# Transformer block: attention, output projection, layer norms and GELU feed-forward

A Trainium2 kernel in raw Bass for eight cores, and a series of changes to it. Each change is traced through the code, then its result is given.

Eight cores each compute 1024 rows of one of four sequences: sixteen-head attention, the output projection with its residual, a layer norm, a GELU feed-forward and a second layer norm. Each engine runs its own stream: the tensor engine sums into eight PSUM banks, the scalar engine applies scales, Exp, Gelu and Sqrt, the vector engine does adds and statistics, gpsimd loads weights as bf16 slabs, and sync moves residual rows and results. During one head's attention steps the tensor engine also works through the next head's K and Q projections and blocks of V as filler. The second feed-forward matmul makes four passes of sixteen slabs over eight row tiles, one bank per tile, and its last pass runs slabs 8 to 15 together for each row tile. The buffers `H`, `X` and `W` are reused many times, and explicit semaphore counts are what orders one engine against another.

## The inputs

The reference program's inputs, by name, type and shape, before any split over the cores:

~~~text
L0_attn_x: float32 [4, 2048, 2048]
L0_attn_Wq: float32 [2048, 2048]
L0_attn_bq: float32 [2048]
L0_attn_Wk: float32 [2048, 2048]
L0_attn_bk: float32 [2048]
L0_attn_Wv: float32 [2048, 2048]
L0_attn_bv: float32 [2048]
L0_attn_Wo: float32 [2048, 2048]
L0_attn_bo: float32 [2048]
L0_attn_spiral_weight: float32 [16]
L0_attn_helix_rotation: float32 [2048]
L0_ffn_proj1: float32 [8192, 2048]
L0_ffn_proj1_bias: float32 [8192]
L0_ffn_proj2: float32 [2048, 8192]
L0_ffn_proj2_bias: float32 [2048]
L0_ffn_gate_w: float32 [2048, 8]
~~~

## The kernel

This version passes the check below. Parts that the changes do not touch are left out, as marked.

~~~python
import contextlib
import math
import numpy as np
import ml_dtypes
import concourse.bass as bass
import concourse.mybir as mybir
from concourse.bass_utils import run_bass_kernel_spmd
F32 = mybir.dt.float32
BF16 = mybir.dt.bfloat16
AF = mybir.ActivationFunctionType
ALU = mybir.AluOpType
AX = mybir.AxisListType
BF = ml_dtypes.bfloat16
PI = math.pi
RSQRT_DH = 1.0 / math.sqrt(128.0)
EPS = 1e-5
NRING = 6
G_P2 = 64
def ring(n):
    return n % NRING
def ring_full(n):
    return 16 * (n // NRING + 1)
def jobs(h):
    return 10 if h < 13 else 6 if h < 15 else 0
def per_step(h):
    return 10 if h < 13 else 8
def norm_step(h):
    return 12 if h < 13 else 13
def turn(h, tc):
    return 18 * h - (h > 0) + tc + (h > 0 and tc > 2) + (h < 15 and tc > norm_step(h))
TR_BANKS = [(6, 7), (0, 1), (2, 3), (6, 7), (2, 3), (6, 7), (2, 3), (1, 3)]
def build():
    nc = bass.Bass("TRN2", target_bir_lowering=False)
    xtc = nc.dram_tensor("xtc", [16, 128, 2048], F32, kind="ExternalInput").ap()
    xn = nc.dram_tensor("xn", [1024, 2048], F32, kind="ExternalInput").ap()
    wqt = nc.dram_tensor("wqt", [16, 128, 2048], F32, kind="ExternalInput").ap()
    wkt = nc.dram_tensor("wkt", [16, 128, 2048], F32, kind="ExternalInput").ap()
    wvc = nc.dram_tensor("wvc", [16, 128, 2048], F32, kind="ExternalInput").ap()
    won = nc.dram_tensor("won", [16, 128, 2048], F32, kind="ExternalInput").ap()
    p1t = nc.dram_tensor("p1t", [64, 128, 2048], F32, kind="ExternalInput").ap()
    p2n = nc.dram_tensor("p2n", [4, 16, 128, 2048], F32, kind="ExternalInput").ap()
    bvr = nc.dram_tensor("bvr", [1, 2048], F32, kind="ExternalInput").ap()
    bor = nc.dram_tensor("bor", [1, 2048], F32, kind="ExternalInput").ap()
    b2r = nc.dram_tensor("b2r", [1, 2048], F32, kind="ExternalInput").ap()
    b1b = nc.dram_tensor("b1b", [128, 64], F32, kind="ExternalInput").ap()
    consts = nc.dram_tensor("consts", [128, 72], F32, kind="ExternalInput").ap()
    ident = nc.dram_tensor("ident", [128, 128], BF16, kind="ExternalInput").ap()
    xbo_scr = nc.dram_tensor("xbo_scr", [1024, 2048], F32, kind="Internal").ap()
    x1_scr = nc.dram_tensor("x1_scr", [1024, 2048], F32, kind="Internal").ap()
    r2_scr = nc.dram_tensor("r2_scr", [1024, 512], F32, kind="Internal").ap()
    out = nc.dram_tensor("out", [1024, 2048], F32, kind="ExternalOutput").ap()
    with contextlib.ExitStack() as ctx:
        def sbuf(name, shape, dt, **kw):
            return ctx.enter_context(nc.sbuf_tensor(name, shape, dt, **kw))
        def sem(name):
            return ctx.enter_context(nc.semaphore(name))
        H = sbuf("H", [128, 65536], BF16, is_transpose_dest=True)
        X = sbuf("X", [128, 16384], BF16)
        W = sbuf("W", [128, NRING * 2048], BF16)
        wslab = [W[:, i * 2048:(i + 1) * 2048] for i in range(NRING)]
        b2_bc = sbuf("b2_bc", [128, 2048], F32)
        bo_bc = sbuf("bo_bc", [128, 2048], F32)
        ident_sb = sbuf("ident_sb", [128, 128], BF16)
        ln_st = [sbuf(f"ln_st{i}", [128, 24], F32) for i in range(8)]
        ln_mv = [sbuf(f"ln_mv{i}", [128, 2], F32) for i in range(8)]
        ln_cols = sbuf("ln_cols", [128, 24], F32)
        ln_sd, ln_rs, ln_nm = [[ln_cols[:, k * 8 + i:k * 8 + i + 1] for i in range(8)]
                               for k in range(3)]
        eps_sb = sbuf("eps_sb", [128, 1], F32)
        pool_a = [H[:, 49152 + i * 1024:49152 + (i + 1) * 1024] for i in range(16)]
# ... lines 71 to 73 left out
        acc = X[:, 9216:11264].bitcast(F32)
        rec = X[:, 11264:13312].bitcast(F32)
        avraw = X[:, 13312:15360].bitcast(F32)
        rec15 = H[:, 28672:30720].bitcast(F32)
        avraw15 = H[:, 30720:32768].bitcast(F32)
        sq_q = X[:, 15360:16384]
        wk = [wslab[0], H[:, 63488:65536]]
        hl = b2_bc[:, 0:1024].bitcast(BF16)
        bv_bc = [b2_bc[:, 1024 + i * 512:1536 + i * 512] for i in range(2)]
        wo_sb = ([H[:, 32768 + i * 2048:32768 + (i + 1) * 2048] for i in range(4)]
                 + wslab[2:6] + [H[:, i * 2048:(i + 1) * 2048] for i in range(8)])
        xb = [H[:, 16384 + i * 4096:20480 + i * 4096].bitcast(F32) for i in range(3)]
        x1bf = [H[:, 40960 + i * 2048:40960 + (i + 1) * 2048] for i in range(2)]
        hid = [H[:, i * 1024:(i + 1) * 1024] for i in range(64)]
        x1ld = [bo_bc[:, i * 512:(i + 1) * 512] for i in range(4)]
        r2a = [X[:, 8192 + i * 1024:9216 + i * 1024].bitcast(F32) for i in range(8)]
        p2_late = [H[:, 16384 + i * 2048:16384 + (i + 1) * 2048] for i in range(4)]
        r2 = [[H[:, i * 1024:(i + 1) * 1024].bitcast(F32) for i in range(8)],
              [X[:, i * 1024:(i + 1) * 1024].bitcast(F32) for i in range(8)],
              [X[:, 8192 + i * 1024:9216 + i * 1024].bitcast(F32) for i in range(8)],
              [H[:, 8192 + i * 1024:9216 + i * 1024].bitcast(F32) for i in range(8)]]
        consts_sb = sbuf("consts_sb", [128, 72], F32)
        helix_sb, bq2_sb, bk2_sb, spiral_bc = [consts_sb[:, i * 16:(i + 1) * 16]
                                               for i in range(4)]
        pick8_sb = consts_sb[:, 64:72]
        t_a = sbuf("t_a", [128, 16], F32)
        t_b = sbuf("t_b", [128, 16], F32)
# ... lines 101 to 119 left out
        ps = ctx.enter_context(nc.psum_tensor("ps", [128, 4096], F32))
# ... lines 121 to 124 left out
        s_bo = sem("s_bo")
        s_bv = [sem("s_bv0"), sem("s_bv1")]
        s_b2 = sem("s_b2")
        s_x = [sem(f"s_x{i}") for i in range(16)]
        s_xp = [sem("s_xp0"), sem("s_xp1")]
        s_xbo = [sem("s_xbo0"), sem("s_xbo1")]
        s_wk = [sem("s_wk0"), sem("s_wk1")]
        s_wq = sem("s_wq")
        s_wv = [sem(f"s_wv{i}") for i in range(4)]
        s_w = [sem(f"s_w{i}") for i in range(NRING)]
        s_wo = [sem(f"s_wo{i}") for i in range(16)]
        s_wl = [sem(f"s_wl{i}") for i in range(4)]
        s_xb = [sem(f"s_xb{i}") for i in range(3)]
        s_x1w = [sem(f"s_x1w{i}") for i in range(3)]
        s_x1r = [sem(f"s_x1r{i}") for i in range(4)]
        s_r2w = sem("s_r2w")
        s_r2r = sem("s_r2r")
        s_out = sem("s_out")
        pe_k, pe_q, pe_v = sem("pe_k"), sem("pe_q"), sem("pe_v")
        pe_nsum, pe_nall = sem("pe_nsum"), sem("pe_nall")
        pe_sc, pe_av, pe_den = sem("pe_sc"), sem("pe_av"), sem("pe_den")
        pe_wo, pe_tr = sem("pe_wo"), sem("pe_tr")
        pe_f1, pe_p2, pe_f2 = sem("pe_f1"), sem("pe_p2"), sem("pe_f2")
        a_trig, a_k, a_q = sem("a_trig"), sem("a_k"), sem("a_q")
        a_ksq, a_qsq, a_exp = sem("a_ksq"), sem("a_qsq"), sem("a_exp")
        a_av, a_den = sem("a_av"), sem("a_den")
        a_sd1, a_x1 = sem("a_sd1"), sem("a_x1")
        a_xt, a_gelu, a_sd2 = sem("a_xt"), sem("a_gelu"), sem("a_sd2")
        a_out = sem("a_out")
        d_trig, d_const, d_v = sem("d_trig"), sem("d_const"), sem("d_v")
        d_nsel, d_nprod = sem("d_nsel"), sem("d_nprod")
# ... lines 156 to 161 left out
        g_out = sem("g_out")
        def x_t(c, i):
            return H[:, c * 8192 + i * 512:c * 8192 + (i + 1) * 512]
        def v_blk(c, b):
            o = 32768 + (c % 2) * 8192 + b * 512
            return H[:, o:o + 512]
        def half(i, n=1024):
            return slice(i * n, (i + 1) * n)
        block = ctx.enter_context(nc.Block())
        @block.sync
        def _(e):
            e.dma_start(out=consts_sb[:], in_=consts[:]).then_inc(s_bias, 16)
            def load_bv(c):
                e.dma_start(out=bv_bc[c % 2],
                            in_=bvr[:, half(c, 512)].to_broadcast([128, 512]),
                            ).then_inc(s_bv[c % 2], 16)
# ... lines 178 to 225 left out
            def x1_load(n):
                p, s = divmod(n, 8)
                e.dma_start(out=x1ld[n % 4],
                            in_=x1_scr[s * 128:(s + 1) * 128, half(p, 512)],
                            ).then_inc(s_x1r[n % 4], 16)
            for n in range(4):
                x1_load(n)
            for n in range(24):
                e.wait_ge(d_r2, n + 1)
                x1_load(n + 4)
                if n < 8:
                    e.dma_start(out=r2_scr[n * 128:(n + 1) * 128, :],
                                in_=r2a[n]).then_inc(s_r2w, 16)
            e.wait_ge(s_r2w, 128)
            e.wait_ge(pe_p2, 50)
            for s in range(8):
                e.dma_start(out=r2[0][s], in_=r2_scr[s * 128:(s + 1) * 128, :],
                            ).then_inc(s_r2r, 16)
            for s in range(8):
                rows = slice(s * 128, (s + 1) * 128)
                if s < 4:
                    e.wait_ge(d_r2, 25 + s)
                    x1_load(28 + s)
                e.wait_ge(d_out, s + 1)
                e.dma_start(out=out[rows, 1536:2048], in_=r2[3][s]).then_inc(s_out, 16)
                e.wait_ge(a_out, 2 * s + 1)
                e.dma_start(out=out[rows, 0:512], in_=r2[0][s]).then_inc(s_out, 16)
                e.wait_ge(g_out, s + 1)
                e.dma_start(out=out[rows, 1024:1536], in_=r2[2][s]).then_inc(s_out, 16)
                e.wait_ge(a_out, 2 * s + 2)
                e.dma_start(out=out[rows, 512:1024], in_=r2[1][s]).then_inc(s_out, 16)
            e.wait_ge(s_out, 512)
        @block.gpsimd
        def _(e):
            def load(dst, src, done):
                e.dma_start(out=dst, in_=src, max_dma_last_dim=8192).then_inc(done, 16)
            load(wk[0], wkt[0], s_wk[0])
            for g in range(4):
                load(H[:, half(g, 2048)], xtc[g], s_x[g])
                load(wslab[2 + g], wvc[g], s_wv[g])
            load(wslab[1], wqt[0], s_wq)
            for i in range(4, 16):
                load(H[:, half(i, 2048)], xtc[i], s_x[i])
            load(wk[1], wkt[1], s_wk[1])
            for h in range(16):
                if h < 15:
                    if h < 14:
                        e.wait_ge(pe_k, 4 * (h + 1))
                        load(wk[h % 2], wkt[h + 2], s_wk[h % 2])
                    e.wait_ge(pe_q, 2 * (h + 1))
                    load(wslab[1], wqt[h + 1], s_wq)
                e.wait_ge(d_nprod, h + 1)
                e.tensor_tensor(nroot[:], nprod[:], half_sb[:], ALU.pow).then_inc(g_root, 1)
                e.wait_ge(g_root, h + 1)
                e.tensor_single_scalar(neg_b[:, h:h + 1], nroot[:], -1.0,
                                       ALU.mult).then_inc(g_negb, 1)
                if h % 4 == 1 and h < 12:
                    e.wait_ge(pe_v, 4 * h + 12)
# ... lines 284 to 293 left out
                if h == 14:
                    e.wait_ge(pe_k, 64)
                    e.wait_ge(pe_q, 32)
                    for d in range(8, 12):
# ... lines 298 to 300 left out
            def slab(n, src):
                load(wslab[ring(n)], src, s_w[ring(n)])
# ... lines 303 to 310 left out
            for n in range(60):
                if n < 6:
                    e.wait_ge(pe_f1, 59 + n)
                else:
                    e.wait_ge(pe_p2, n - 5)
                slab(G_P2 + n, p2n[n // 16][n % 16])
            e.wait_ge(pe_p2, 54)
            for i in range(4):
                e.dma_start(out=p2_late[i], in_=p2n[3][12 + i],
                            max_dma_last_dim=8192).then_inc(s_wl[i], 16)
            for s in range(8):
                e.wait_ge(d_nm2, s + 1)
                e.tensor_scalar(r2[2][s], r2[2][s], ln_rs[s][:], ln_nm[s][:],
                                ALU.mult, ALU.add).then_inc(g_out, 1)
        @block.tensor
        def _(t):
            def k_mm(h, c, i, b):
                return t.matmul(bank[b], wk[h % 2][:, half(i, 128)], x_t(c, i),
                                start=(i == 0), stop=(i == 15))
            def q_mm(c, i, b):
                return t.matmul(bank[b], wslab[1][:, half(i, 128)], x_t(c, i),
                                start=(i == 0), stop=(i == 15))
            def v_mm(blk, i, b):
                return t.matmul(bank[b], x_t(blk // 4, i)[:, half(blk % 4, 128)],
                                wslab[2 + i // 4][:, half(i % 4, 512)],
                                start=(i == 0), stop=(i == 15))
            def norm_sums(h, dst):
                t.wait_ge(a_ksq, 2 * (h + 1))
                t.wait_ge(a_qsq, h + 1)
                for c in range(4):
                    t.matmul(dst[32 * c:32 * c + 32, 0:512], ones_sq_sb[:, 0:32],
                             hl[:, half(c, 512)], start=True, stop=True)
                for c in range(2):
                    ins = t.matmul(dst[64 * c:64 * c + 64, 512:1024],
                                   ones_sq_sb[:, 0:64], sq_q[:, half(c, 512)],
                                   start=True, stop=True)
                ins.then_inc(pe_nsum, 1)
            def norm_all(h, dst):
                t.wait_ge(d_nsel, h + 1)
                t.matmul(dst[:, 0:8], onesf_sb[:], nsel[:], start=True,
                         stop=True).then_inc(pe_nall, 1)
            for g in range(4):
                t.wait_ge(s_x[g], 16)
                if g == 0:
                    t.wait_ge(s_wk[0], 16)
                for i in range(4 * g, 4 * g + 4):
                    ins = k_mm(0, 0, i, 0)
                if g == 3:
                    ins.then_inc(pe_k, 1)
                t.wait_ge(s_wv[g], 16)
                for b in range(4):
                    for i in range(4 * g, 4 * g + 4):
                        ins = v_mm(b, i, 2 + b)
                    if g == 3:
                        ins.then_inc(pe_v, 1)
            t.wait_ge(s_wq, 16)
            for i in range(16):
                ins = q_mm(0, i, 1)
            ins.then_inc(pe_q, 1)
            for g in range(4):
                t.wait_ge(s_x[4 + g], 16)
                for i in range(4 * g, 4 * g + 4):
                    ins = k_mm(0, 1, i, 6)
                if g == 3:
                    ins.then_inc(pe_k, 1)
                for i in range(4 * g, 4 * g + 4):
                    ins = q_mm(1, i, 7)
                if g == 3:
                    ins.then_inc(pe_q, 1)
# ... lines 380 to 389 left out
                    if g == 3:
                        ins.then_inc(pe_v, 1)
            def k_job(c, b):
                for i in range(16):
                    if i % 4 == 0:
                        t.wait_ge(s_x[4 * c + i // 4], 16)
                    ins = k_mm(0, c, i, b)
                ins.then_inc(pe_k, 1)
            def v_job(blk, b, i0=0, i1=16):
                for i in range(i0, i1):
                    ins = v_mm(blk, i, b)
                if i1 == 16:
                    ins.then_inc(pe_v, 1)
# ... lines 403 to 416 left out
            def filler(h, u):
                j, i = divmod(u, 16)
                b = 6 + j % 2
                if i == 0:
                    if j < 2:
                        if h == 0:
                            t.wait_ge((a_k, a_q)[j], 2)
                        elif h <= 13:
                            t.wait_ge(d_v, 4 * h + 11 + j)
                        else:
                            t.wait_ge(a_q, 2 * h + 1 + j)
                    elif j < 6:
                        t.wait_ge(a_k, 4 * (h + 1) + j - 1)
                    elif j < 8:
                        t.wait_ge(a_q, 2 * (h + 1) + j - 5)
                    else:
                        t.wait_ge(d_v, 4 * h + j + 5)
                if u == 0:
                    t.wait_ge(s_wk[(h + 1) % 2], 16 * ((h + 1) // 2 + 1))
                if u == 64:
                    t.wait_ge(s_wq, 16 * (h + 2))
                if j == 6 and h % 4 == 1 and i % 4 == 0:
                    t.wait_ge(s_wv[i // 4], 16 * (h // 4 + 2))
                if j < 4:
                    ins = k_mm(h + 1, j, i, b)
                elif j < 6:
                    ins = q_mm(j - 4, i, b)
                else:
                    ins = v_mm((12 + 4 * h + j - 6) % 16, i, b)
                if i == 15:
                    ins.then_inc(pe_k if j < 4 else pe_q if j < 6 else pe_v, 1)
            def fill(h, u0, u1):
                for u in range(u0, min(u1, 16 * jobs(h))):
                    filler(h, u)
            def p_v(n):
                h, tc = divmod(n, 16)
                t.wait_ge(a_exp, n + 1)
                if tc == 0 and h > 0:
                    t.wait_ge(a_av, h)
                if h % 4 == 0 and tc in (0, 12, 13, 14, 15):
                    t.wait_ge(d_v, 4 * h + max(12, tc + 1))
                for sc in range(2):
                    ins = t.matmul(bank[4 + sc], v_blk(h // 4, tc)[:, half(h % 4, 128)],
                                   pbuf[n % 3][:, half(sc, 512)],
                                   start=(tc == 0), stop=(tc == 15))
                ins.then_inc(pe_av, 1)
            def denom(h, dst):
                t.wait_ge(d_hl, h + 1)
                for sc in range(2):
                    for part in range(2):
                        ins = t.matmul(dst[:, half(sc, 512)], ones_sq_sb[:],
                                       hl[:, half(2 * part + sc, 512)],
                                       start=(part == 0), stop=(part == 1))
                ins.then_inc(pe_den, 1)
            def wo_ready(d):
                t.wait_ge(s_wo[d], 16)
                t.wait_ge(d_norm, d + 1)
            def wo_mm(s, d, c):
                ins = t.matmul(bank[s * 4 + c], pool_a[d][:, half(s, 128)],
                               wo_sb[d][:, half(c, 512)], start=(d == 0), stop=(d == 15))
                if d == 15:
                    ins.then_inc(pe_wo, 1)
            for h in range(16):
                t.wait_ge(a_k, 4 * (h + 1))
                t.wait_ge(a_q, 2 * (h + 1))
                for tc in range(16):
# ... lines 483 to 510 left out
                    if tc == norm_step(h) + 1 and h < 15:
                        norm_all(h + 1, pair[(k + 1) % 2])
                    u = per_step(h) * tc
                    fill(h, u, u + per_step(h) // 2)
                    if n == 0:
                        norm_all(0, pair[1])
                    if (h == 14 and tc >= 13) or (h == 15 and 2 <= tc < 13):
                        if h == 14:
                            t.wait_ge(a_q, 32)
                        d = tc - 13 if h == 14 else tc + 1
                        wo_ready(d)
                        for c in (2, 3):
                            wo_mm(1, d, c)
                    if n == 255:
                        t.wait_ge(a_exp, 255)
                        for d in range(3):
                            for c in (0, 1):
                                wo_mm(0, d, c)
                    if n > 0:
                        p_v(n - 1)
# ... lines 531 to 535 left out
            def transposes(s):
                t.wait_ge(d_x1bf, s + 1)
                for k in range(2):
                    dst = bank[TR_BANKS[s][k]].bitcast(BF16)
                    for i in range(8):
                        c = (k * 8 + i) * 128
                        ins = t.transpose(dst[:, i * 128:(i + 1) * 128],
                                          x1bf[s % 2][:, c:c + 128], ident_sb[:])
                    ins.then_inc(pe_tr, 1)
# ... lines 545 to 588 left out
            def f1(ho, c, b):
                for i in range(16):
                    ins = t.matmul(bank[b], wslab[ring(ho)][:, half(i, 128)],
                                   X[:, i * 1024 + c * 512:i * 1024 + (c + 1) * 512],
                                   start=(i == 0), stop=(i == 15))
                return ins
# ... lines 595 to 608 left out
            for ho in range(4, 64):
                b0 = 2 * (ho % 4)
                t.wait_ge(s_w[ring(ho)], ring_full(ho))
                t.wait_ge(a_gelu, ho - 3)
                for i in range(16):
# ... lines 614 to 618 left out
            for p in range(4):
                groups = ([[2 * i, 2 * i + 1] for i in range(8)] if p < 3 else
                          [[2 * i, 2 * i + 1] for i in range(4)] + [list(range(8, 16))])
                for slabs in groups:
                    for s in range(8):
                        if slabs[0] == 0:
                            if p == 0:
                                if s % 2 == 0:
                                    t.wait_ge(a_gelu, 61 + s // 2)
                            else:
                                t.wait_ge(d_r2, 8 * (p - 1) + s + 1)
                        for sl in slabs:
                            g = G_P2 + p * 16 + sl
                            if s == 0:
                                if p == 3 and sl >= 12:
                                    t.wait_ge(s_wl[sl - 12], 16)
                                else:
                                    t.wait_ge(s_w[ring(g)], ring_full(g))
                            w = p2_late[sl - 12] if p == 3 and sl >= 12 else wslab[ring(g)]
                            for i in range(4):
                                k = sl * 4 + i
                                ins = t.matmul(bank[s], hid[k][:, half(s, 128)],
                                               w[:, half(i, 512)],
                                               start=(k == 0), stop=(k == 63))
                            if s == 7:
                                ins.then_inc(pe_p2, 1)
                            elif sl == 15:
                                ins.then_inc(pe_f2, 1)
        @block.scalar
        def _(a):
            a.wait_ge(d_trig, 1)
            a.activation(out=sinv[:], in_=w_sb[:], func=AF.Sin)
            a.drain()
            a.activation(out=cosv[:], in_=cw_sb[:], func=AF.Sin).then_inc(a_trig, 1)
            a.activation(out=warm[:], in_=eps_sb[:], func=AF.Exp)
            a.wait_ge(d_const, 1)
            def k_out(h, c):
                a.wait_ge(pe_k, 4 * h + c + 1)
                a.activation(out=kbuf[h % 2][:, half(c, 512)], in_=k_from(h, c),
                             func=AF.Identity, scale=sinv[:, h:h + 1],
                             bias=bks[:, h:h + 1]).then_inc(a_k, 1)
            def q_out(h, c):
                a.wait_ge(pe_q, 2 * h + c + 1)
                a.activation(out=qbuf[h % 2][:, half(c, 512)], in_=q_from(h, c),
                             func=AF.Identity, scale=qsc[:, h:h + 1],
                             bias=bqs[:, h:h + 1]).then_inc(a_q, 1)
            def k_from(h, c):
                return bank[(0, 6, 4, 4)[c]] if h == 0 else bank[6 + c % 2]
            def q_from(h, c):
                return bank[(1, 7)[c]] if h == 0 else bank[6 + c % 2]
            def k_square(h, i):
                a.wait_ge(a_k, 4 * h + 2 * i + 2)
                a.activation(out=hl[:, half(i)], in_=kbuf[h % 2][:, half(i)],
                             func=AF.Square).then_inc(a_ksq, 1)
            def q_square(h):
                a.wait_ge(a_q, 2 * h + 2)
                a.activation(out=sq_q, in_=qbuf[h % 2],
                             func=AF.Square).then_inc(a_qsq, 1)
            def p_v_out(h):
                a.wait_ge(pe_av, 16 * (h + 1))
                if 0 < h < 15:
                    a.wait_ge(d_norm, h)
                a.activation(out=avraw if h < 15 else avraw15, in_=ps_av, func=AF.Copy).then_inc(a_av, 1)
            def denom_out(h, src):
                a.wait_ge(pe_den, h + 1)
                a.activation(out=rec if h < 15 else rec15, in_=src, func=AF.Copy).then_inc(a_den, 1)
            k_out(0, 0)
            q_out(0, 0)
# ... lines 687 to 693 left out
            for h in range(16):
                for tc in range(16):
# ... lines 696 to 702 left out
                    a.activation(out=pbuf[n % 3], in_=pair[turn(h, tc) % 2], func=AF.Exp,
                                 bias=neg_b[:, h:h + 1]).then_inc(a_exp, 1)
                    if tc == 0 and h > 0:
                        p_v_out(h - 1)
# ... lines 707 to 723 left out
            def xt_copy(s):
                for k in range(2):
                    a.wait_ge(pe_tr, 2 * s + k + 1)
                    a.activation(
                        out=X[:, k * 8192:(k + 1) * 8192].rearrange(
                            "p (i c) -> p i c", c=1024)[:, :, half(s, 128)],
                        in_=bank[TR_BANKS[s][k]].bitcast(BF16).rearrange(
                            "p (i c) -> p i c", c=128),
                        func=AF.Copy).then_inc(a_xt, 1)
            for s in range(8):
                if s > 1:
                    xt_copy(s - 1)
                a.wait_ge(d_mv1, s + 1)
                a.activation(out=ln_sd[s][:], in_=ln_mv[s][:, 1:2], func=AF.Sqrt,
                             bias=eps_sb[:]).then_inc(a_sd1, 1)
                a.wait_ge(d_x1bf, s + 1)
                a.activation(out=xb[s % 3], in_=xb[s % 3], func=AF.Identity,
                             scale=ln_rs[s][:], bias=ln_nm[s][:]).then_inc(a_x1, 1)
                if s == 1:
                    xt_copy(0)
            xt_copy(7)
            a.wait_ge(s_late, 32)
            for ho in range(64):
                a.wait_ge(pe_f1, ho + 1)
                if ho == 16:
                    a.wait_ge(s_x1w[0], 48)
                    a.wait_ge(s_x1w[1], 48)
                    a.wait_ge(s_x1w[2], 32)
                a.activation(out=hid[ho], in_=ps[:, half(ho % 4)], func=AF.Gelu,
                             bias=b1_sb[:, ho:ho + 1]).then_inc(a_gelu, 1)
            for s in range(8):
                a.wait_ge(d_mv2, s + 1)
                a.activation(out=ln_sd[s][:], in_=ln_mv[s][:, 1:2], func=AF.Sqrt,
                             bias=eps_sb[:]).then_inc(a_sd2, 1)
                a.wait_ge(d_nm2, s + 1)
                for c in range(2):
                    a.activation(out=r2[c][s], in_=r2[c][s], func=AF.Identity,
                                 scale=ln_rs[s][:], bias=ln_nm[s][:]).then_inc(a_out, 1)
        @block.vector
        def _(v):
            v.memset(eps_sb[:], EPS)
            v.memset(half_sb[:], 0.5)
            v.memset(ones_sq_sb[:], 1.0)
            v.memset(onesf_sb[:], 1.0)
            v.wait_ge(s_bias, 16)
            v.tensor_single_scalar(t_a[:], helix_sb, PI, ALU.is_gt)
            v.drain()
            v.scalar_tensor_tensor(t_b[:], t_a[:], -2 * PI, helix_sb,
                                   ALU.mult, ALU.add)
# ... lines 773 to 781 left out
            v.scalar_tensor_tensor(cw_sb[:], t_a[:], -2 * PI, t_b[:],
                                   ALU.mult, ALU.add).then_inc(d_trig, 1)
            v.wait_ge(a_trig, 1)
            v.scalar_tensor_tensor(qsc[:], cosv[:], RSQRT_DH, spiral_bc,
# ... lines 786 to 790 left out
            def v_out(m, b):
                c = m // 16
                v.wait_ge(pe_v, m + 1)
                if m % 16 == 0:
                    v.wait_ge(s_bv[c % 2], 16 * (c // 2 + 1))
                    if c >= 2:
                        v.wait_ge(pe_av, 64 * (c - 1))
                v.tensor_add(v_blk(c, m % 16), bank[b], bv_bc[c % 2]).then_inc(d_v, 1)
            def norm_pick(h, src):
                v.wait_ge(pe_nsum, h + 1)
                v.tensor_reduce(nmax[:], src.rearrange("p (n f) -> p n f", n=2), AX.X,
                                ALU.max)
                v.drain()
                v.tensor_scalar(nsel[:, 0:4], pick8_sb[:, 0:4], nmax[:, 0:1], None, ALU.mult)
                v.tensor_scalar(nsel[:, 4:8], pick8_sb[:, 4:8], nmax[:, 1:2], None,
                                ALU.mult).then_inc(d_nsel, 1)
            def norm_out(h, src):
                v.wait_ge(pe_nall, h + 1)
                v.tensor_reduce(nbc[:], src[:, 0:8].rearrange("p (n f) -> p n f", n=2),
                                AX.X, ALU.max)
                v.drain()
                if h > 0:
                    v.wait_ge(g_root, h)
                v.tensor_scalar(nprod[:], nbc[:, 0:1], nbc[:, 1:2], 1e-30, ALU.mult,
                                ALU.add).then_inc(d_nprod, 1)
            def recip(h, i):
                v.wait_ge(a_den, h + 1)
                r = rec if h < 15 else rec15
                v.reciprocal(r[:, half(i, 256)], r[:, half(i, 256)])
            def normalise(h):
                v.wait_ge(a_av, h + 1)
                v.drain()
                v.tensor_mul(pool_a[h], avraw if h < 15 else avraw15,
                             rec if h < 15 else rec15).then_inc(d_norm, 1)
            def add_bo(i):
                v.wait_ge(s_xp[i % 2], 16 * (i // 2 + 1))
                v.tensor_add(xpiece[i % 2][:], xpiece[i % 2][:],
                             bo_bc[:, half(i % 4, 512)]).then_inc(d_xbo, 1)
# ... lines 829 to 833 left out
            for h in range(16):
                for tc in range(16):
# ... lines 836 to 844 left out
                    if tc > 1:
                        v.wait_ge(a_exp, n + 1)
                        v.drain()
                        v.tensor_add(acc, acc, pbuf[n % 3]).then_inc(d_acc, 1)
                    if 0 < h < 15 and 3 <= tc <= 6:
                        recip(h - 1, tc - 3)
                    if 0 < h < 15 and tc == 7:
                        normalise(h - 1)
                    if 0 < h < 12 and tc in (1, 8, 10) and (h, tc) != (11, 10):
                        if h == 1 and tc == 1:
                            v.wait_ge(s_bo, 16)
                        add_bo(3 * h - 3 + (1, 8, 10).index(tc))
                    for j in range(6, jobs(h)):
                        if tc == (16 * j + 15) // per_step(h):
                            v_out(6 + 4 * h + j, 6 + j % 2)
                    if tc == 15:
                        v.drain()
                        v.tensor_copy(hl[:, half(0)], acc)
                        v.drain()
                        v.tensor_sub(hl[:, half(1)], acc, hl[:, half(0)]).then_inc(d_hl, 1)
            for h in (14, 15):
# ... lines 866 to 868 left out
            for s in range(8):
                v.wait_ge(s_xb[s % 3], 16 * (s // 3 + 1))
                for c in range(4):
                    v.wait_ge(pe_wo, 4 * s + c + 1)
                    v.tensor_add(xb[s % 3][:, half(c, 512)], bank[(s % 2) * 4 + c],
                                 xb[s % 3][:, half(c, 512)]).then_inc(d_r1, 1)
                    v.drain()
                    v.bn_stats(ln_st[s][:, c * 6:(c + 1) * 6], xb[s % 3][:, half(c, 512)])
                v.drain()
                v.bn_aggr(ln_mv[s][:], ln_st[s][:]).then_inc(d_mv1, 1)
                v.wait_ge(a_sd1, s + 1)
                v.reciprocal(ln_rs[s][:], ln_sd[s][:])
                v.drain()
                v.scalar_tensor_tensor(ln_nm[s][:], ln_mv[s][:, 0:1], -1.0, ln_rs[s][:],
                                       ALU.mult, ALU.mult)
                v.drain()
                if s >= 2:
                    v.wait_ge(pe_tr, 2 * (s - 1))
                v.tensor_scalar(x1bf[s % 2], xb[s % 3], ln_rs[s][:], ln_nm[s][:],
                                ALU.mult, ALU.add).then_inc(d_x1bf, 1)
            v.wait_ge(s_b2, 16)
            def add_b2(n):
                v.wait_ge(s_x1r[n % 4], 16 * (n // 4 + 1))
                v.tensor_add(x1ld[n % 4], x1ld[n % 4], b2_bc[:, half(n // 8, 512)])
            for p in range(4):
                r_p = r2a if p == 0 else r2[p]
                for s in range(8):
                    n = p * 8 + s
                    if s % 4 == 0:
                        for k in range(4):
                            add_b2(n + k)
                        v.drain()
                    if s < 7:
                        v.wait_ge(pe_f2, 7 * p + s + 1)
                    else:
                        v.wait_ge(pe_p2, 16 * p + 16)
                    if p == 2 and s == 0:
                        v.wait_ge(s_r2w, 128)
                    v.tensor_add(r_p[s], bank[s], x1ld[n % 4]).then_inc(d_r2, 1)
                    v.drain()
                    v.bn_stats(ln_st[s][:, p * 6:(p + 1) * 6], r_p[s])
                    if p == 3:
                        if s == 0:
                            v.wait_ge(s_r2r, 128)
                        v.drain()
                        v.bn_aggr(ln_mv[s][:], ln_st[s][:]).then_inc(d_mv2, 1)
                        v.wait_ge(a_sd2, s + 1)
                        v.reciprocal(ln_rs[s][:], ln_sd[s][:])
                        v.drain()
                        v.scalar_tensor_tensor(ln_nm[s][:], ln_mv[s][:, 0:1], -1.0,
                                               ln_rs[s][:], ALU.mult,
                                               ALU.mult).then_inc(d_nm2, 1)
                        v.drain()
                        v.tensor_scalar(r2[3][s], r2[3][s], ln_rs[s][:], ln_nm[s][:],
                                        ALU.mult, ALU.add).then_inc(d_out, 1)
    return nc
def stage_inputs(L0_attn_x, L0_attn_Wq, L0_attn_bq, L0_attn_Wk, L0_attn_bk,
                 L0_attn_Wv, L0_attn_bv, L0_attn_Wo, L0_attn_bo,
                 L0_attn_spiral_weight, L0_attn_helix_rotation,
                 L0_ffn_proj1, L0_ffn_proj1_bias, L0_ffn_proj2,
                 L0_ffn_proj2_bias, L0_ffn_gate_w):
    f = np.float32
    p2 = np.asarray(L0_ffn_proj2, f)
    def slabs(W, oc, ec):
        A = np.asarray(W, f).T
        return np.ascontiguousarray(
            A.reshape(ec, 128, oc, 128).transpose(2, 1, 0, 3)
        ).reshape(oc, 128, ec * 128)
    def chunks(A):
        return np.ascontiguousarray(
            A.reshape(4, 4, 128, 4, 512).transpose(3, 0, 2, 1, 4)
        ).reshape(16, 128, 2048)
    pick8 = np.zeros((128, 8), f)
    for n in range(4):
        pick8[32 * n, n] = 1
        pick8[64 * (n % 2), 4 + n] = 1
    def by_head(a):
        return np.asarray(a, f).reshape(16, 128).T
    consts = np.concatenate(
        [by_head(L0_attn_helix_rotation), by_head(L0_attn_bq), by_head(L0_attn_bk),
         np.tile(np.asarray(L0_attn_spiral_weight, f), (128, 1)), pick8], axis=1)
    shared = {
        "wqt": slabs(L0_attn_Wq, 16, 16),
        "wkt": slabs(L0_attn_Wk, 16, 16),
        "wvc": chunks(np.asarray(L0_attn_Wv, f).T),
        "won": np.ascontiguousarray(np.asarray(L0_attn_Wo, f).T).reshape(16, 128, 2048),
        "p1t": slabs(L0_ffn_proj1, 64, 16),
        "p2n": np.ascontiguousarray(
            p2.T.reshape(16, 4, 128, 4, 512).transpose(3, 0, 2, 1, 4)
        ).reshape(4, 16, 128, 2048),
        "bvr": np.asarray(L0_attn_bv, f).reshape(1, 2048),
        "bor": np.asarray(L0_attn_bo, f).reshape(1, 2048),
        "b2r": np.asarray(L0_ffn_proj2_bias, f).reshape(1, 2048),
        "b1b": np.ascontiguousarray(
            np.asarray(L0_ffn_proj1_bias, f).reshape(64, 128).T),
        "consts": consts,
        "ident": np.eye(128, dtype=BF),
    }
    x = np.asarray(L0_attn_x, f)
    in_maps = []
    for c in range(8):
        b, half = divmod(c, 2)
        xtb = x[b].T
        own = xtb[:, half * 1024:(half + 1) * 1024]
        other = xtb[:, (1 - half) * 1024:(2 - half) * 1024]
        m = dict(shared)
        m["xtc"] = chunks(np.concatenate([own, other], axis=1))
        m["xn"] = np.ascontiguousarray(x[b][half * 1024:(half + 1) * 1024])
        in_maps.append(m)
    return in_maps
def kernel(**inputs):
    in_maps = stage_inputs(**inputs)
    nc = build()
    res = run_bass_kernel_spmd(nc, in_maps, core_ids=list(range(8)))
    out = np.empty((4, 2048, 2048), np.float32)
    for c in range(8):
        b, half = divmod(c, 2)
        out[b, half * 1024:(half + 1) * 1024, :] = res.results[c]["out"]
    return out
~~~

## The check

Each version is built for the chip and then run in the instruction-level simulator with its race detector on. The run must end, and the outputs must be finite and agree with the reference within bounds. A version can fail by a data race (a PSUM bank conflict among them), a semaphore race, a deadlock, NaN or inf, wrong values, a read of memory that it has not written, or a refusal by the build. The simulator fills memory that was never written with NaN and refuses most reads of bytes that still belong to an earlier tile.

## Change 1, to the kernel above

~~~diff
--- before.py
+++ after.py
@@ -77,7 +77,6 @@
         rec15 = H[:, 28672:30720].bitcast(F32)
         avraw15 = H[:, 30720:32768].bitcast(F32)
         sq_q = X[:, 15360:16384]
-        wk = [wslab[0], H[:, 63488:65536]]
         hl = b2_bc[:, 0:1024].bitcast(BF16)
         bv_bc = [b2_bc[:, 1024 + i * 512:1536 + i * 512] for i in range(2)]
         wo_sb = ([H[:, 32768 + i * 2048:32768 + (i + 1) * 2048] for i in range(4)]
@@ -128,8 +127,8 @@
         s_x = [sem(f"s_x{i}") for i in range(16)]
         s_xp = [sem("s_xp0"), sem("s_xp1")]
         s_xbo = [sem("s_xbo0"), sem("s_xbo1")]
-        s_wk = [sem("s_wk0"), sem("s_wk1")]
-        s_wq = sem("s_wq")
+        s_wk0 = [sem(f"s_wk0_{i}") for i in range(4)]
+        s_wk, s_wq = sem("s_wk"), sem("s_wq")
         s_wv = [sem(f"s_wv{i}") for i in range(4)]
         s_w = [sem(f"s_w{i}") for i in range(NRING)]
         s_wo = [sem(f"s_wo{i}") for i in range(16)]
@@ -259,19 +258,17 @@
         def _(e):
             def load(dst, src, done):
                 e.dma_start(out=dst, in_=src, max_dma_last_dim=8192).then_inc(done, 16)
-            load(wk[0], wkt[0], s_wk[0])
             for g in range(4):
+                load(wslab[0][:, half(g, 512)], wkt[0][:, half(g, 512)], s_wk0[g])
                 load(H[:, half(g, 2048)], xtc[g], s_x[g])
                 load(wslab[2 + g], wvc[g], s_wv[g])
             load(wslab[1], wqt[0], s_wq)
             for i in range(4, 16):
                 load(H[:, half(i, 2048)], xtc[i], s_x[i])
-            load(wk[1], wkt[1], s_wk[1])
             for h in range(16):
                 if h < 15:
-                    if h < 14:
-                        e.wait_ge(pe_k, 4 * (h + 1))
-                        load(wk[h % 2], wkt[h + 2], s_wk[h % 2])
+                    e.wait_ge(pe_k, 4 * (h + 1))
+                    load(wslab[0], wkt[h + 1], s_wk)
                     e.wait_ge(pe_q, 2 * (h + 1))
                     load(wslab[1], wqt[h + 1], s_wq)
                 e.wait_ge(d_nprod, h + 1)
@@ -324,8 +321,8 @@
                                 ALU.mult, ALU.add).then_inc(g_out, 1)
         @block.tensor
         def _(t):
-            def k_mm(h, c, i, b):
-                return t.matmul(bank[b], wk[h % 2][:, half(i, 128)], x_t(c, i),
+            def k_mm(c, i, b):
+                return t.matmul(bank[b], wslab[0][:, half(i, 128)], x_t(c, i),
                                 start=(i == 0), stop=(i == 15))
             def q_mm(c, i, b):
                 return t.matmul(bank[b], wslab[1][:, half(i, 128)], x_t(c, i),
@@ -350,11 +347,10 @@
                 t.matmul(dst[:, 0:8], onesf_sb[:], nsel[:], start=True,
                          stop=True).then_inc(pe_nall, 1)
             for g in range(4):
+                t.wait_ge(s_wk0[g], 16)
                 t.wait_ge(s_x[g], 16)
-                if g == 0:
-                    t.wait_ge(s_wk[0], 16)
                 for i in range(4 * g, 4 * g + 4):
-                    ins = k_mm(0, 0, i, 0)
+                    ins = k_mm(0, i, 0)
                 if g == 3:
                     ins.then_inc(pe_k, 1)
                 t.wait_ge(s_wv[g], 16)
@@ -370,7 +366,7 @@
             for g in range(4):
                 t.wait_ge(s_x[4 + g], 16)
                 for i in range(4 * g, 4 * g + 4):
-                    ins = k_mm(0, 1, i, 6)
+                    ins = k_mm(1, i, 6)
                 if g == 3:
                     ins.then_inc(pe_k, 1)
                 for i in range(4 * g, 4 * g + 4):
@@ -393,7 +389,7 @@
                 for i in range(16):
                     if i % 4 == 0:
                         t.wait_ge(s_x[4 * c + i // 4], 16)
-                    ins = k_mm(0, c, i, b)
+                    ins = k_mm(c, i, b)
                 ins.then_inc(pe_k, 1)
             def v_job(blk, b, i0=0, i1=16):
                 for i in range(i0, i1):
@@ -432,13 +428,13 @@
                     else:
                         t.wait_ge(d_v, 4 * h + j + 5)
                 if u == 0:
-                    t.wait_ge(s_wk[(h + 1) % 2], 16 * ((h + 1) // 2 + 1))
+                    t.wait_ge(s_wk, 16 * (h + 1))
                 if u == 64:
                     t.wait_ge(s_wq, 16 * (h + 2))
                 if j == 6 and h % 4 == 1 and i % 4 == 0:
                     t.wait_ge(s_wv[i // 4], 16 * (h // 4 + 2))
                 if j < 4:
-                    ins = k_mm(h + 1, j, i, b)
+                    ins = k_mm(j, i, b)
                 elif j < 6:
                     ins = q_mm(j - 4, i, b)
                 else:
~~~

The change drops the second K weight buffer, so every head's slab goes through `wslab[0]`, and loads the first slab in four pieces on `s_wk0`. Two things are to be checked: whether the `pe_k` wait before each reload of `wslab[0]` covers every matmul that reads the old slab, and whether the `s_wk` and `s_wk0` waits match their loads without a circular wait.

Head h's K sums are four chunks of sixteen `k_mm` calls, the sixteenth of each raising `pe_k`. Matmuls complete in program order, so `e.wait_ge(pe_k, 4 * (h + 1))` passes after all 64 readers of slab h. Slab h + 1 is read in `filler(h, u)`, behind `t.wait_ge(s_wk, 16 * (h + 1))`. For head 15's slab, `e.wait_ge(pe_k, 64)` stands in the gpsimd stream ahead of every `slab` call, so the ring's reuse of `wslab[0]` is covered.

`s_wk` receives one load for each h from 0 to 14, and the wait at u = 0 asks for h + 1 of them. Piece g holds columns 512g to 512g + 511, the weights of i = 4g to 4g + 3, read after `t.wait_ge(s_wk0[g], 16)`.

No circle closes. The reload for loop h needs `pe_k` from the filler of loop h - 1, or from the opening chunks when h = 0. The earlier wait for `d_nprod` at h needs `norm_all` of head h - 1, issued in loop h - 2, or in loop 0 when h = 1. Both precede loop h on the tensor engine.

Verdict: it passes the check.

Result: the version passed the check.

## Change 2, to the kernel above

~~~diff
--- before.py
+++ after.py
@@ -756,9 +756,11 @@
                 a.activation(out=ln_sd[s][:], in_=ln_mv[s][:, 1:2], func=AF.Sqrt,
                              bias=eps_sb[:]).then_inc(a_sd2, 1)
                 a.wait_ge(d_nm2, s + 1)
-                for c in range(2):
-                    a.activation(out=r2[c][s], in_=r2[c][s], func=AF.Identity,
-                                 scale=ln_rs[s][:], bias=ln_nm[s][:]).then_inc(a_out, 1)
+                a.activation(out=r2[0][s], in_=r2[0][s], func=AF.Identity,
+                             scale=ln_rs[s][:], bias=ln_nm[s][:]).then_inc(a_out, 1)
+                a.wait_ge(a_out, s + 1)
+                a.dma_start(out=out[s * 128:(s + 1) * 128, 0:512],
+                            in_=r2[0][s]).then_inc(s_out, 16)
         @block.vector
         def _(v):
             v.memset(eps_sb[:], EPS)
~~~

The change makes the scalar engine normalise only `r2[0][s]` in the last loop and issue that tile's store to `out` itself. Two things are to be checked: whether the `a_out` increments reach every value that the sync engine waits for, and whether each `r2[1][s]` is normalised before its store to `out`.

`a_out` now rises once per `s`, 8 times in all. The sync engine waits for `2 * s + 1` and `2 * s + 2`, up to 16, which 8 increments never reach, so it would stall. The c = 1 activation is gone, so `r2[1][s]` keeps the sum that `tensor_add` put there in pass 1, and its store would send unnormalised rows.

A third fault comes before both. The scalar engine issues a store of `r2[0][s]` to `out[s * 128:(s + 1) * 128, 0:512]`, while the sync engine keeps `e.dma_start(out=out[rows, 0:512], in_=r2[0][s])`. At s = 0 both follow the same event, `a_out` at 1, one on the Activation queue and one on the SP queue.

Both add 16 to `s_out`, which sync reads only at `e.wait_ge(s_out, 512)`. The page "DMA: Bandwidth & Descriptors" of the Trainium skill gives a waited completion semaphore as the only order between DMAs. Two unordered writes of `out[0:128, 0:512]` race at s = 0, before the stall. Their bytes are equal, so this double write alone would not harm a chip.

Verdict: it fails with a data race.

Result: the version failed with a data race.

~~~text
RaceCondition: Single-core race (core 0)
WRITE(out) without proper synchronization with prior op WRITE(out) that updates s_out to 32, but this WRITE only waited on s_out >= 0. Both are SDMA packets (numbered per (queue, engine) ring, over the whole run, in the order their producers registered them): prior is packets on HWDGE queue of Activation (qActDynamicHW) engines 0,1,2,3,4,5,6,7,8,9,10,11,12,13,14,15 (#0 on engine 0); current is packets on HWDGE queue of SP (qSPDynamicHW) engines 0,1,2,3,4,5,6,7,8,9,10,11,12,13,14,15 (#135 on engine 0): different DMA queues, and nothing but a waited semaphore orders packets across queues. Remedy [cut]
[cut]
~~~

## Change 3, to the kernel above

This one passes the check and is taken as given; later changes start from it.

~~~diff
--- before.py
+++ after.py
@@ -875,7 +875,7 @@
                     v.drain()
                     v.bn_stats(ln_st[s][:, c * 6:(c + 1) * 6], xb[s % 3][:, half(c, 512)])
                 v.drain()
-                v.bn_aggr(ln_mv[s][:], ln_st[s][:]).then_inc(d_mv1, 1)
+                v.bn_aggr(ln_mv[s][:], ln_st[s][:, 0:24]).then_inc(d_mv1, 1)
                 v.wait_ge(a_sd1, s + 1)
                 v.reciprocal(ln_rs[s][:], ln_sd[s][:])
                 v.drain()
~~~

## Change 4, on top of change 3

~~~diff
--- before.py
+++ after.py
@@ -61,7 +61,7 @@
         b2_bc = sbuf("b2_bc", [128, 2048], F32)
         bo_bc = sbuf("bo_bc", [128, 2048], F32)
         ident_sb = sbuf("ident_sb", [128, 128], BF16)
-        ln_st = [sbuf(f"ln_st{i}", [128, 24], F32) for i in range(8)]
+        ln_st = [sbuf(f"ln_st{i}", [128, 24 if i < 7 else 30], F32) for i in range(8)]
         ln_mv = [sbuf(f"ln_mv{i}", [128, 2], F32) for i in range(8)]
         ln_cols = sbuf("ln_cols", [128, 24], F32)
         ln_sd, ln_rs, ln_nm = [[ln_cols[:, k * 8 + i:k * 8 + i + 1] for i in range(8)]
@@ -87,11 +87,11 @@
         hid = [H[:, i * 1024:(i + 1) * 1024] for i in range(64)]
         x1ld = [bo_bc[:, i * 512:(i + 1) * 512] for i in range(4)]
         r2a = [X[:, 8192 + i * 1024:9216 + i * 1024].bitcast(F32) for i in range(8)]
-        p2_late = [H[:, 16384 + i * 2048:16384 + (i + 1) * 2048] for i in range(4)]
+        p2_late = [H[:, 8192 + i * 2048:8192 + (i + 1) * 2048] for i in range(4)]
         r2 = [[H[:, i * 1024:(i + 1) * 1024].bitcast(F32) for i in range(8)],
               [X[:, i * 1024:(i + 1) * 1024].bitcast(F32) for i in range(8)],
               [X[:, 8192 + i * 1024:9216 + i * 1024].bitcast(F32) for i in range(8)],
-              [H[:, 8192 + i * 1024:9216 + i * 1024].bitcast(F32) for i in range(8)]]
+              [H[:, 16384 + i * 1024:17408 + i * 1024].bitcast(F32) for i in range(8)]]
         consts_sb = sbuf("consts_sb", [128, 72], F32)
         helix_sb, bq2_sb, bk2_sb, spiral_bc = [consts_sb[:, i * 16:(i + 1) * 16]
                                                for i in range(4)]
@@ -145,6 +145,7 @@
         pe_sc, pe_av, pe_den = sem("pe_sc"), sem("pe_av"), sem("pe_den")
         pe_wo, pe_tr = sem("pe_wo"), sem("pe_tr")
         pe_f1, pe_p2, pe_f2 = sem("pe_f1"), sem("pe_p2"), sem("pe_f2")
+        pe_last = sem("pe_last")
         a_trig, a_k, a_q = sem("a_trig"), sem("a_k"), sem("a_q")
         a_ksq, a_qsq, a_exp = sem("a_ksq"), sem("a_qsq"), sem("a_exp")
         a_av, a_den = sem("a_av"), sem("a_den")
@@ -246,13 +247,11 @@
                 if s < 4:
                     e.wait_ge(d_r2, 25 + s)
                     x1_load(28 + s)
-                e.wait_ge(d_out, s + 1)
+                e.wait_ge(d_out, 2 * s + 1)
                 e.dma_start(out=out[rows, 1536:2048], in_=r2[3][s]).then_inc(s_out, 16)
-                e.wait_ge(a_out, 2 * s + 1)
-                e.dma_start(out=out[rows, 0:512], in_=r2[0][s]).then_inc(s_out, 16)
                 e.wait_ge(g_out, s + 1)
                 e.dma_start(out=out[rows, 1024:1536], in_=r2[2][s]).then_inc(s_out, 16)
-                e.wait_ge(a_out, 2 * s + 2)
+                e.wait_ge(d_out, 2 * s + 2)
                 e.dma_start(out=out[rows, 512:1024], in_=r2[1][s]).then_inc(s_out, 16)
             e.wait_ge(s_out, 512)
         @block.gpsimd
@@ -314,7 +313,7 @@
                 else:
                     e.wait_ge(pe_p2, n - 5)
                 slab(G_P2 + n, p2n[n // 16][n % 16])
-            e.wait_ge(pe_p2, 54)
+            e.wait_ge(pe_p2, 52)
             for i in range(4):
                 e.dma_start(out=p2_late[i], in_=p2n[3][12 + i],
                             max_dma_last_dim=8192).then_inc(s_wl[i], 16)
@@ -634,12 +633,15 @@
                                     t.wait_ge(s_wl[sl - 12], 16)
                                 else:
                                     t.wait_ge(s_w[ring(g)], ring_full(g))
+                            if p == 3 and s == 7 and sl >= 8:
+                                continue
                             w = p2_late[sl - 12] if p == 3 and sl >= 12 else wslab[ring(g)]
                             for i in range(4):
                                 k = sl * 4 + i
                                 ins = t.matmul(bank[s], hid[k][:, half(s, 128)],
                                                w[:, half(i, 512)],
-                                               start=(k == 0), stop=(k == 63))
+                                               start=(k == 0),
+                                               stop=(k == (31 if p == 3 and s == 7 else 63)))
                             if s == 7:
                                 ins.then_inc(pe_p2, 1)
                             elif sl == 15:
@@ -898,15 +900,26 @@
                         for k in range(4):
                             add_b2(n + k)
                         v.drain()
-                    if s < 7:
-                        v.wait_ge(pe_f2, 7 * p + s + 1)
+                    if p == 3 and s == 5:
+                        v.wait_ge(pe_p2, 56)
+                        v.tensor_add(r_p[7], bank[7], x1ld[3])
+                    if p == 3 and s == 7:
+                        for hf in range(2):
+                            cs = half(hf, 256)
+                            v.wait_ge(pe_last, hf + 1)
+                            v.tensor_add(r_p[7][:, cs], bank[hf][:, 0:256], r_p[7][:, cs])
+                            v.drain()
+                            v.bn_stats(ln_st[7][:, 18 + hf * 6:24 + hf * 6], r_p[7][:, cs])
                     else:
-                        v.wait_ge(pe_p2, 16 * p + 16)
-                    if p == 2 and s == 0:
-                        v.wait_ge(s_r2w, 128)
-                    v.tensor_add(r_p[s], bank[s], x1ld[n % 4]).then_inc(d_r2, 1)
-                    v.drain()
-                    v.bn_stats(ln_st[s][:, p * 6:(p + 1) * 6], r_p[s])
+                        if s < 7:
+                            v.wait_ge(pe_f2, 7 * p + s + 1)
+                        else:
+                            v.wait_ge(pe_p2, 16 * p + 16)
+                        if p == 2 and s == 0:
+                            v.wait_ge(s_r2w, 128)
+                        v.tensor_add(r_p[s], bank[s], x1ld[n % 4]).then_inc(d_r2, 1)
+                        v.drain()
+                        v.bn_stats(ln_st[s][:, p * 6:(p + 1) * 6], r_p[s])
                     if p == 3:
                         if s == 0:
                             v.wait_ge(s_r2r, 128)
@@ -919,8 +932,9 @@
                                                ln_rs[s][:], ALU.mult,
                                                ALU.mult).then_inc(d_nm2, 1)
                         v.drain()
-                        v.tensor_scalar(r2[3][s], r2[3][s], ln_rs[s][:], ln_nm[s][:],
-                                        ALU.mult, ALU.add).then_inc(d_out, 1)
+                        for c in (3, 1):
+                            v.tensor_scalar(r2[c][s], r2[c][s], ln_rs[s][:], ln_nm[s][:],
+                                            ALU.mult, ALU.add).then_inc(d_out, 1)
     return nc
 def stage_inputs(L0_attn_x, L0_attn_Wq, L0_attn_bq, L0_attn_Wk, L0_attn_bk,
                  L0_attn_Wv, L0_attn_bv, L0_attn_Wo, L0_attn_bo,
~~~

The change moves `p2_late` and `r2[3]`, finishes row tile 7 of the last pass in two halves awaited on `pe_last`, adds `r2[1]` normalisation to the vector engine, and drops the sync engine's `r2[0]` store. Two things are to be checked: whether matmuls supply both halves and increment `pe_last`, and whether every `out` quarter is stored so that `s_out` reaches 512.

`pe_last` is new here, and its only use is `v.wait_ge(pe_last, hf + 1)`. The `continue` drops row tile 7's matmuls for slabs 8 to 15, and the diff adds none to feed `bank[hf][:, 0:256]`, so the vector engine would stop at s = 7. The sync loop now issues three stores per row tile, 24 × 16 = 384 against `e.wait_ge(s_out, 512)`, and `out[rows, 0:512]` is not stored. Both faults bite only at the end of the last pass.

Row tile 0 breaks before them. The vector engine raises `d_nm2` to 1 and goes on to `for c in (3, 1):`, whose second step rewrites `r2[1][0]` in place. The scalar engine, released by that same count, still runs `for c in range(2):`, and its c = 1 activation also rewrites `r2[1][0]` in place.

The vector engine's latest wait on the scalar engine is `a_sd2` at 1, raised by the Sqrt ahead of both activations. `v.drain()` empties only its own pipe. The two engines therefore read and write `X[:, 0:1024]` unordered, and those rows can be normalised twice.

Verdict: it fails with a data race.

Result: the version failed with a data race.

~~~text
RaceCondition: Single-core race (core 0)
READ(X) without proper synchronization with prior op WRITE(X) which is Activation instruction #534, but this READ is only synchronized with Activation instructions through #532.
Prior Instruction I-12060 : ACT Activation out=[dt.float32@X_set:[[8192, 128], [1, 512]]] in=[dt.float32@X_set:[[8192, 128], [1, 512]], dt.float32@ln_cols_set+16:[[24, 128], [1, 1]], dt.float32@ln_cols_set+8:[[24, 128], [1, 1]], 0] func=ActivationFunctionType.Identity  update:S[a_out]++1
[cut]
~~~
